# A change to a kernel

A Trainium2 kernel in raw Bass. Each change is traced through the code before it is run; then its result is given, and at the end why.

## The kernel

This version passes the check below. Parts that the changes do not touch are left out, as marked.

~~~python
import concourse.bass as bass
from concourse import mybir
# ... lines 3 to 9 stand in the diff
    P = 128
    B, S, D = x.shape
    NT = S // P
    TILES = B * NT
    DC = D // P
    DH = q_scale.shape[0]
    H = null_bias.shape[0]
    INNER = H * DH
    PAIRS = H // 2
    HALF = INNER // 2
    KVN = 2 * DH + H
    QUAD = 4
    TW = S + P
    SCALE, LN_EPS, L2_EPS = 8.0, 1e-5, 1e-12
# ... lines 24 to 30 stand in the diff
    with ctx:
        def sb(name, shape, dt=f32):
            return ctx.enter_context(nc.sbuf_tensor(name, shape, dt))
        def sem(name):
            return ctx.enter_context(nc.semaphore(name))
        wq_h, wq_l = sb("wq_h", [P, DC, INNER], f32r), sb("wq_l", [P, DC, INNER], f32r)
# ... lines 37 to 70 stand in the diff
        o_st, o_mv, o_ve, o_rs = sb("o_st", [P, 6]), sb("o_mv", [P, 2]), sb("o_ve", [P, 1]), sb("o_rs", [P, 1])
        g_norm_c, b2_c, v_null = sb("g_norm_c", [P, DC]), sb("b2_c", [H, 1]), sb("v_null", [P, 1])
        w2_sb, pos = sb("w2_sb", [P, DC, H]), sb("pos", [P, NT])
        s_st, s_mv, s_ve, s_rs = sb("s_st", [P, NT, 6]), sb("s_mv", [P, NT, 2]), sb("s_ve", [P, NT]), sb("s_rs", [P, NT])
        psum = [ctx.enter_context(nc.psum_tensor(f"bank{i}", [P, 512], f32)) for i in range(8)]
        score_bank, pT_bank, o_bank, m0, m1 = psum[0:SR], psum[SR:SR + 2], psum[5], psum[6], psum[7]
        x_loaded = [sem(f"x_loaded{i}") for i in range(4)]
        y_stored = [sem(f"y_stored{i}") for i in range(2)]
        mask_loaded = sem("mask_loaded")
        xT_made, kv_made, q_made, qT_made = sem("xT_made"), sem("kv_made"), sem("q_made"), sem("qT_made")
# ... lines 81 to 86 stand in the diff
        xTl_ready, norm2_done, norm2c_done, q_norm_done = sem("xTl_ready"), sem("norm2_done"), sem("norm2c_done"), sem("q_norm_done")
        k_norm_done, qTl_ready, kTl_ready, mask_ready = sem("k_norm_done"), sem("qTl_ready"), sem("kTl_ready"), sem("mask_ready")
        biased, null_d_done, den_done, rden_done = sem("biased"), sem("null_d_done"), sem("den_done"), sem("rden_done")
        pT_odd, oTl_ready = sem("pT_odd"), sem("oTl_ready")
        o_st_done, o_mv_done, o_ve_done, z_done, y_done = sem("o_st_done"), sem("o_mv_done"), sem("o_ve_done"), sem("z_done"), sem("y_done")
# ... lines 92 to 97 stand in the diff
        k_null_ve, k_null_rs, v_null_placed = sem("k_null_ve"), sem("k_null_rs"), sem("v_null_placed")
        mlp_link, mlp_ve, mlp_rs, mlp_affine = sem("mlp_link"), sem("mlp_ve"), sem("mlp_rs"), sem("mlp_affine")
        mlp_tanh, mlp_silu, hT_made, hT_ready, h2_made = sem("mlp_tanh"), sem("mlp_silu"), sem("hT_made"), sem("hT_ready"), sem("h2_made")
# ... lines 101 to 112 stand in the diff
        hT = probs[:, 16:20, :]
        mlp_h, mlp_w1, mlp_w0 = bias[:, 0:4, :], bias[:, 4:8, :], bias[:, 8, :]
        mlp_b, mlp_g = (bias[:, 9, :], bias[:, 11, :]), (bias[:, 10, :], bias[:, 12, :])
        tanh = [bias[:, 13 + i, :] for i in range(3)]
        block = ctx.enter_context(nc.Block())
        def need(eng, semaphore, value):
            if not isinstance(value, int) or value > 0:
                eng.wait_ge(semaphore, value)
# ... lines 121 to 124 left out
        def tile_of(b, j):
            return b * NT + j
        def real(b, j, offset=0):
            return not isinstance(b, int) or 0 <= b * NT + j + offset < TILES
        def where(b, j, offset):
            return b + (j + offset) // NT, (j + offset) % NT
# ... lines 131 to 143 left out
        def head_at(b, j, h, lag):
            off, hh = (h - lag) // H, (h - lag) % H
            bb, jj = where(b, j, off)
            return bb, jj, hh, real(b, j, off)
        def lo_half(eng, dst, src, hi):
            return eng.tensor_tensor(dst, src, hi.bitcast(f32), ALU.subtract)
        @block.sync
        def _(sp):
# ... lines 152 to 154 left out
            sp.dma_start(k_null, bcast(cond[0, :])).then_inc(dma_small, 16)
            sp.dma_start(qk_tmp[:, 0, :], bcast(q_scale)).then_inc(dma_small, 16)
            sp.dma_start(qk_tmp[:, 1, :], bcast(k_scale)).then_inc(dma_small, 16)
            for i in range(2):
                sp.dma_start(v_null[i * DH:(i + 1) * DH, :], cond[1, :].rearrange("(p a) -> p a", a=1)).then_inc(dma_small, 16)
# ... lines 160 to 167 left out
            sp.dma_start(wkv_f[:, :, 0:2 * DH], wkv.rearrange("(c p) n -> p c n", p=P)).then_inc(dma_wkv, 16)
# ... lines 169 to 172 left out
            sp.dma_start(table_dram, table).then_inc(table_stored, 16)
# ... lines 174 to 178 left out
            for i in range(4):
                hs = H // 4
                src = bass.AP(table_dram.tensor, i * hs * TW, [[1, P], [TW, hs], [1, S]])
                sp.dma_start(probs[:, i * hs:(i + 1) * hs, :], src).then_inc(table_back[i], 16)
            def step(b, j, h):
                if h == 0 and real(b, j, 3):
                    bb, jj = where(b, j, 3)
                    need_apart(sp, y_done, tile_of(bb, jj) - 4 + 1)
                    sp.dma_start(x_in[:, jj, :], x_v[bb, jj]).then_inc(x_loaded[jj], 16)
                if h == 0 and j == 2 and real(b, j, 2):
                    need_apart(sp, mask_ready, b + 1)
                    sp.dma_start(mask_u8[:], bcast(mask[b + 1, :])).then_inc(mask_loaded, 16)
                if h == H - 1 and real(b, j, -1):
                    bb, jj = where(b, j, -1)
                    need_apart(sp, y_done, tile_of(bb, jj) + 1)
# ... lines 194 to 198 left out
        def _(pe):
            pe.wait_ge(v_null_placed, 1)
            pe.wait_ge(dma_wout, 16)
            for p in range(PAIRS):
                last = nc.tensor.matmul(psum[7][0:H, :], v_null_sel[:, p, :], wout_stage[:, p, :], start=(p == 0), stop=(p == PAIRS - 1))
            last.then_inc(null_w_made, 1)
            pe.wait_ge(ident_made, 2)
            pe.wait_ge(dma_mlp, 7 * 16)
            for layer in range(2):
                pe.wait_ge(mlp_silu, NT * (layer + 1))
                if layer == 1:
                    pe.wait_ge(null_w_ready, 1)
                for c in range(DC):
                    for t in range(NT):
                        last = nc.tensor.transpose(psum[4 * layer + c][:, t * P:(t + 1) * P], mlp_h[:, t, c * P:(c + 1) * P], ident[:])
                    last.then_inc(hT_made, 1)
                pe.wait_ge(hT_ready, DC * (layer + 1))
                if layer == 0:
                    for t in range(NT):
                        for c in range(DC):
                            last = nc.tensor.matmul(psum[t][:], hT[:, c, t * P:(t + 1) * P], mlp_w1[:, c, :], start=(c == 0), stop=(c == DC - 1))
                        last.then_inc(h2_made, 1)
            for c in range(DC):
                last = nc.tensor.matmul(psum[0][0:H, :], w2_sb[:, c, :], hT[:, c, :], start=(c == 0), stop=(c == DC - 1))
            last.then_inc(table_made, 1)
            pe.wait_ge(table_ready, 1)
            for h in range(H):
                if h % 4 == 0:
                    pe.wait_ge(table_back[h // 4], 16)
                if h >= 8:
                    pe.wait_ge(bias_odd if h % 2 else bias_even, (h - 8) // 2 + 1)
                nc.tensor.matmul(psum[h % 8][:], flip[:], probs[:, h, :], start=True, stop=True).then_inc(flipped, 1)
# ... lines 231 to 236 stand in the diff
                return nc.tensor.matmul(dst, a_l, b_h, start=False, stop=last)
            def piece(b, j, h):
                up, (ub, uj) = real(b, j, 1), where(b, j, 1)
                U = tile_of(ub, uj)
                down, (ob, oj) = real(b, j, -1), where(b, j, -1)
# ... lines 242 to 283 stand in the diff
                    for p in range(PAIRS):
                        three(m1[:], oT_h[:, p, :], oT_l[:, p, :], wo_h[:, p, :], wo_l[:, p, :], p == 0, False)
                    nc.tensor.matmul(m1[:], null_pT[:], null_w[:], start=False, stop=True).then_inc(out_made, 1)
            def step(b, j, h):
                bb, jj, hh, there = head_at(b, j, h, LAG_T)
                if there:
                    s = tile_of(bb, jj) * H + hh
                    need(pe, scaled, tile_of(bb, jj) * PAIRS + hh // 2 + 1)
                    need(pe, pT_odd if hh % 2 else pT_even, tile_of(bb, jj) * PAIRS + hh // 2)
                    for k in range(jj + 1):
                        last = nc.tensor.transpose(pT_bank[hh % 2][:, k * P:(k + 1) * P], probs[:, hh, k * P:(k + 1) * P], ident[:])
                    last.then_inc(pT_made, 1)
                bb, jj, hh, there = head_at(b, j, h, LAG_V)
                if there and hh % 2:
                    T, m = tile_of(bb, jj), hh // 2
                    need(pe, pT_even, T * PAIRS + m + 1)
                    need(pe, pT_odd, T * PAIRS + m + 1)
                    if m == 0:
                        need(pe, v_copied, T + 1)
                    if m % 4 == 0:
                        need(pe, oTl_ready, 2 * T + m // 4)
                    c = (m % 4) * P
                    for k in range(jj + 1):
                        for i in range(2):
                            last = nc.tensor.matmul(o_bank[i * DH:(i + 1) * DH, c:c + P], v[:, k, :],
                                                    probs[:, TR + (hh - 1 + i) % PR, k * P:(k + 1) * P],
                                                    start=(k == 0), stop=(k == jj))
                    last.then_inc(pv_made, 1)
                piece(b, j, h)
                if real(b, j):
                    T, n = tile_of(b, j), (j + 1) * P
# ... lines 315 to 329 stand in the diff
            for t in range(NT):
                act.wait_ge(mlp_affine, t + 1)
                if t == 3:
                    act.wait_ge(mlp_silu, 1)
                nc.scalar.activation(tanh[t % 3], mlp_h[:, t, :], ACT.Tanh, scale=0.5).then_inc(mlp_tanh, 1)
            act.wait_ge(dma_wq, 16)
            act.wait_ge(dma_small, 9 * 16)
            for c in range(DC):
                nc.scalar.activation(wq_h[:, c, :], wq_stage[:, c, :], ACT.Copy, scale=g_norm_c[:, c:c + 1]).then_inc(wqh_made, 1)
            for layer in range(2):
                for c in range(DC):
                    act.wait_ge(hT_made, DC * layer + c + 1)
                    if layer == 1 and c == 0:
                        act.wait_ge(h2_made, NT)
                    nc.scalar.activation(hT[:, c, :], psum[4 * layer + c][:], ACT.Copy, scale=0.5).then_inc(hT_ready, 1)
                if layer == 0:
# ... lines 346 to 354 stand in the diff
                        act.wait_ge(mlp_affine, NT + t + 1)
                        act.wait_ge(mlp_silu, t + (2 if t < 3 else NT + 1 - 3))
                        nc.scalar.activation(tanh[(t + 1) % 3], mlp_h[:, t, :], ACT.Tanh, scale=0.5).then_inc(mlp_tanh, 1)
            for h in range(0, H, 2):
                act.wait_ge(flipped, h + 1)
                nc.scalar.activation(bias[:, h, :], psum[h % 8][:], ACT.Copy).then_inc(bias_even, 1)
            def step(b, j, h):
                bb, jj, hh, there = head_at(b, j, h, LAG_T)
                if there and hh % 2 == 0:
                    T = tile_of(bb, jj)
                    need(act, pT_made, T * H + hh + 1)
                    need(act, pv_made, T * PAIRS + hh // 2 - PR // 2 + 1)
                    n = (jj + 1) * P
                    nc.scalar.activation(probs[:, TR + hh % PR, 0:n], pT_bank[0][:, 0:n], ACT.Copy).then_inc(pT_even, 1)
                up, (ub, uj) = real(b, j, 1), where(b, j, 1)
# ... lines 370 to 395 stand in the diff
                        O = tile_of(ob, oj)
# ... lines 397 to 412 stand in the diff
                    nc.scalar.activation(probs[:, h, 0:n], probs[:, h, 0:n], ACT.Exp, bias=neg_max[:, j % 2, h:h + 1],
                                         scale=-1.0, accum_out=sums[:, j % 2, h:h + 1]).then_inc(exp_done, 1)
                    if h % QUAD == QUAD - 1:
                        q = slice(h - QUAD + 1, h + 1)
                        need(act, null_d_done, T * QUAD + h // QUAD + 1)
                        nc.scalar.activation(null_e[:, j % 2, q], null_d[:, j % 2, q], ACT.Exp).then_inc(null_e_done, 1)
            run(act, step)
        @block.vector
        def _(dve):
            linked = [0]
            def link(ins):
                linked[0] += 1
                ins.then_inc(mlp_link, 1)
                dve.wait_ge(mlp_link, linked[0])
            dve.wait_ge(dma_small, 9 * 16)
            dve.wait_ge(zeroed, 1)
            for i in range(2):
                rows = slice(i * DH, (i + 1) * DH)
                flat = v_null_sel.rearrange("p a h -> p (a h)")
                link(nc.vector.tensor_copy(flat[rows, i:i + (PAIRS - 1) * (H + 2) + 1:H + 2], v_null[rows, :].to_broadcast([DH, PAIRS])))
            link(nc.vector.tensor_scalar(neg_null_bias[:], neg_null_bias[:], -1.0, None, ALU.mult))
            link(nc.vector.scalar_tensor_tensor(qk_scale[:], qk_tmp[:, 0, :], SCALE, qk_tmp[:, 1, :], ALU.mult, ALU.mult))
            nc.vector.tensor_tensor(k_null_sq, k_null, k_null, ALU.mult).then_inc(v_null_placed, 1)
            dve.wait_ge(v_null_placed, 1)
            link(nc.vector.tensor_reduce(norm2[:, 0, 0:1], k_null_sq, AX.X, ALU.add))
            nc.vector.tensor_scalar(norm2c[:, 0, 0:1], norm2[:, 0, 0:1], L2_EPS ** 2, None, ALU.max).then_inc(k_null_ve, 1)
            def layer_norm(layer):
                for t in range(NT):
                    link(nc.vector.bn_stats(s_st[:, t, :], mlp_h[:, t, :]))
                    link(nc.vector.bn_aggr(s_mv[:, t, :], s_st[:, t, :]))
                nc.vector.tensor_scalar(s_ve[:], s_mv[:, :, 1], LN_EPS, None, ALU.add).then_inc(mlp_ve, 1)
                dve.wait_ge(mlp_rs, layer + 1)
                for t in range(NT):
                    link(nc.vector.tensor_scalar(mlp_h[:, t, :], mlp_h[:, t, :], s_mv[:, t, 0:1], s_rs[:, t:t + 1], ALU.subtract, ALU.mult))
                    nc.vector.tensor_tensor(mlp_h[:, t, :], mlp_h[:, t, :], mlp_g[layer], ALU.mult).then_inc(mlp_affine, 1)
                for t in range(NT):
                    dve.wait_ge(mlp_tanh, NT * layer + t + 1)
                    nc.vector.scalar_tensor_tensor(mlp_h[:, t, :], tanh[(t + layer) % 3], 1.0, mlp_h[:, t, :], ALU.add, ALU.mult).then_inc(mlp_silu, 1)
            dve.wait_ge(dma_mlp, 7 * 16)
            dve.wait_ge(pos_made, 1)
            for t in range(NT):
                link(nc.vector.scalar_tensor_tensor(mlp_h[:, t, :], mlp_w0, pos[:, t:t + 1], mlp_b[0], ALU.mult, ALU.add))
            layer_norm(0)
            dve.wait_ge(k_null_rs, 1)
# ... lines 457 to 463 stand in the diff
                dve.wait_ge(wk_null, c + 1)
# ... lines 465 to 470 stand in the diff
            layer_norm(1)
            dve.wait_ge(woh_made, 1)
            lo_half(nc.vector, wo_l[:].rearrange("p c n -> p (c n)"), wout_stage.rearrange("p c n -> p (c n)"),
                    wo_h[:].rearrange("p c n -> p (c n)")).then_inc(dve_staged, 1)
            dve.wait_ge(table_made, 1)
            nc.vector.memset(table[:, S:TW], MASKED).then_inc(table_tail, 1)
            nc.vector.tensor_scalar(table[:, 0:S], psum[0][0:H, :], b2_c[:], None, ALU.add).then_inc(table_ready, 1)
            dve.wait_ge(wkh_made, DC)
            for c in range(DC):
                last = nc.vector.scalar_tensor_tensor(wk_l[:, c, :], wkv_f[:, c, :], g_norm_c[:, c:c + 1], wk_h[:, c, :], ALU.mult, ALU.subtract)
            last.then_inc(dve_staged, 1)
            for h in range(1, H, 2):
                dve.wait_ge(flipped, h + 1)
                nc.vector.tensor_copy(bias[:, h, :], psum[h % 8][:]).then_inc(bias_odd, 1)
            def step(b, j, h):
                bb, jj, hh, there = head_at(b, j, h, LAG_T)
                if there and hh % 2:
                    T = tile_of(bb, jj)
                    need(dve, pT_made, T * H + hh + 1)
                    need(dve, pv_made, T * PAIRS + hh // 2 - PR // 2 + 1)
                    n = (jj + 1) * P
                    nc.vector.tensor_copy(probs[:, TR + hh % PR, 0:n], pT_bank[1][:, 0:n]).then_inc(pT_odd, 1)
                up, (ub, uj) = real(b, j, 1), where(b, j, 1)
# ... lines 494 to 527 stand in the diff
                        need(dve, oTh_ready, 2 * tile_of(ob, oj) + grp + 1)
                        lo_half(nc.vector, oT_l[:, grp * 4:grp * 4 + 4, :].rearrange("p c n -> p (c n)"), o_bank[:],
                                oT_h[:, grp * 4:grp * 4 + 4, :].rearrange("p c n -> p (c n)")).then_inc(oTl_ready, 1)
                if real(b, j, 2):
                    lb, lj = where(b, j, 2)
                    L = tile_of(lb, lj)
# ... lines 534 to 540 left out
                    if h == 13:
                        need(dve, x_rs_done, L + 1)
                        need(dve, xT_made, L)
                        nc.vector.tensor_scalar(x_norm[:], x_in[:, lj, :], x_mv[:, 0:1], x_rs[:], ALU.subtract, ALU.mult).then_inc(x_norm_done, 1)
                ob, oj = where(b, j, -1)
                O = tile_of(ob, oj)
                if real(b, j, -1) and h == OUT_AT + 1:
                    need(dve, out_made, O + 1)
                    nc.vector.bn_stats(o_st[:], m1[:]).then_inc(o_st_done, 1)
                    need_apart(dve, o_st_done, O + 1)
                    nc.vector.bn_aggr(o_mv[:], o_st[:]).then_inc(o_mv_done, 1)
                    need(dve, o_mv_done, O + 1)
                    nc.vector.tensor_scalar(o_ve[:], o_mv[:, 1:2], LN_EPS, None, ALU.add).then_inc(o_ve_done, 1)
# ... lines 554 to 566 stand in the diff
                        need(dve, neg_null_s_done, T + 1)
                    need(dve, scores_made, T * H + h + 1)
                    need_apart(dve, pT_made, (T - 1) * H + h + 1)
                    nc.vector.tensor_tensor_reduce(out=probs[:, h, 0:n], in0=score_bank[(j * H + h) % SR][:, 0:n],
                                                   in1=bias[:, h, S - n:S], scale=-1.0,
                                                   scalar=neg_null_s[:, j % 2, h:h + 1], op0=ALU.add, op1=ALU.min,
                                                   accum_out=neg_max[:, j % 2, h:h + 1]).then_inc(biased, 1)
                    if h % QUAD == QUAD - 1:
                        q = slice(h - QUAD + 1, h + 1)
                        need(dve, biased, T * H + h + 1)
                        nc.vector.tensor_tensor(null_d[:, j % 2, q], neg_max[:, j % 2, q], neg_null_s[:, j % 2, q], ALU.subtract).then_inc(null_d_done, 1)
                qb, qj, qh, there = head_at(b, j, h, 1)
                if there and h % QUAD == 0:
                    Q = tile_of(qb, qj) * 4 + qh // QUAD
                    q = slice(qh - QUAD + 1, qh + 1)
                    need(dve, null_e_done, Q + 1)
                    nc.vector.tensor_tensor(den[:, qj % 2, q], sums[:, qj % 2, q], null_e[:, qj % 2, q], ALU.add).then_inc(den_done, 1)
                    need(dve, den_done, Q + 1)
                    nc.vector.reciprocal(rden[:, qj % 2, q], den[:, qj % 2, q]).then_inc(rden_done, 1)
                if real(b, j, -1) and h == OUT_AT + 2:
                    need(dve, z_done, O + 1)
                    need(dve, o_rs_done, O + 1)
                    nc.vector.scalar_tensor_tensor(y[:, oj % 2, :], y[:, oj % 2, :], o_rs[:], x_in[:, oj, :], ALU.mult, ALU.add).then_inc(y_done, 1)
            run(dve, step)
        @block.gpsimd
        def _(pool):
            nc.gpsimd.memset(v_null_sel, 0.0).then_inc(zeroed, 1)
# ... lines 594 to 603 stand in the diff
                                    pattern=[[1, P]], channel_multiplier=1).then_inc(ident_made, 1)
            pool.wait_ge(k_null_ve, 1)
            nc.gpsimd.tensor_tensor(rnorm[:, 0, 0:1], norm2c[:, 0, 0:1], neg_half[:, 0:1], ALU.pow).then_inc(k_null_rs, 1)
            for layer in range(2):
                pool.wait_ge(mlp_ve, layer + 1)
                nc.gpsimd.tensor_tensor(s_rs[:], s_ve[:], neg_half[:, 0:NT], ALU.pow).then_inc(mlp_rs, 1)
            def step(b, j, h):
                qb, qj, qh, there = head_at(b, j, h, 1)
                if there and h % QUAD == 0:
                    T, n = tile_of(qb, qj), (qj + 1) * P
                    need(pool, rden_done, T * 4 + qh // QUAD + 1)
                    for i in range(2):
                        lo = qh - 3 + 2 * i
                        nc.gpsimd.tensor_tensor(probs[:, lo:lo + 2, 0:n], probs[:, lo:lo + 2, 0:n],
                                                rden[:, qj % 2, lo:lo + 2].unsqueeze(2).to_broadcast([P, 2, n]), ALU.mult).then_inc(scaled, 1)
# ... lines 619 to 628 stand in the diff
                    need(pool, rnorm_done, U + 1)
                    nc.gpsimd.tensor_tensor(null_s[:], kv[:, uj % 2, 2 * DH:KVN], rnorm[:, uj % 2, 0:H], ALU.mult).then_inc(null_s_done, 1)
                    need(pool, null_s_done, U + 1)
                    nc.gpsimd.tensor_tensor(neg_null_s[:, uj % 2, :], neg_null_bias[:], null_s[:], ALU.subtract).then_inc(neg_null_s_done, 1)
                if real(b, j) and h == 10:
                    T = tile_of(b, j)
                    if j == 0:
                        need(pool, pv_made, T * PAIRS)
                    need_apart(pool, kv_copied, T + 1)
                    nc.gpsimd.tensor_copy(v[:, j, :], kv[:, j % 2, DH:2 * DH]).then_inc(v_copied, 1)
                if real(b, j, 2) and h == 11:
                    lb, lj = where(b, j, 2)
                    need(pool, x_ve_done, tile_of(lb, lj) + 1)
                    nc.gpsimd.tensor_tensor(x_rs[:], x_ve[:], neg_half[:, 0:1], ALU.pow).then_inc(x_rs_done, 1)
                if real(b, j, -1) and h == OUT_AT + 1:
                    ob, oj = where(b, j, -1)
                    need(pool, o_ve_done, tile_of(ob, oj) + 1)
# ... lines 646 to 650 left out
def kernel(**inputs):
# ... lines 652 to 656 left out
    for name in _INS:
        a = np.ascontiguousarray(inputs[name])
        if a.dtype == np.bool_:
            a = a.view(np.uint8)
        arrays[f"in_{name}"] = a
        args.append(nc.dram_tensor(f"in_{name}", a.shape, mybir.dt.from_np(a.dtype), kind="ExternalInput").ap())
    S, H = inputs['x'].shape[1], inputs['L0_cond_null_attn_bias'].shape[0]
    args.append(nc.dram_tensor("bias_table", (H, S + 128), mybir.dt.float32, kind="Internal").ap())
    args.append(nc.dram_tensor("out", inputs['x'].shape, mybir.dt.float32, kind="ExternalOutput").ap())
# ... lines 666 to 668 left out
~~~

## The check

Each version is built for the chip and then run in the instruction-level simulator with its race detector on. The run must end, and the outputs must be finite and agree with the reference within bounds. A version can fail by a data race, a semaphore race, a deadlock, NaN or inf, wrong values, a read of memory that it has not written, or a refusal by the build. The simulator fills memory that was never written with NaN and refuses most reads of bytes that still belong to an earlier tile.

## Change 1, to the kernel above

~~~diff
--- before.py
+++ after.py
@@ -3,7 +3,7 @@
 from contextlib import ExitStack
 def cond_attention_kernel(nc, x, cond, mask, g_norm, wq, wkv, q_scale, k_scale, null_bias,
                           w0, b0, g0, w1, b1, g1, w2, b2, wout, g_out, table_dram, out):
-    f32, f32r, bf16, u8 = mybir.dt.float32, mybir.dt.float32r, mybir.dt.bfloat16, mybir.dt.uint8
+    f32, f32r, u8 = mybir.dt.float32, mybir.dt.float32r, mybir.dt.uint8
     ALU = mybir.AluOpType
     ACT = mybir.ActivationFunctionType
     AX = mybir.AxisListType
@@ -24,7 +24,10 @@
     MASKED = -1.5e38
     LAG_T, LAG_V = 8, 10
     TR, PR, SR = 16, 4, 3
-    X_AT, KV_AT, Q0_AT, Q1_AT, QT0_AT, P0T_AT, QT1_AT, OUT_AT, KT_AT = 0, 2, 4, 5, 10, 11, 12, 13, 14
+    X_AT, KV_AT, Q_AT, NULL_AT, OUT_AT, KT_AT = 0, 2, (5, 6), 9, 11, 13
+    NORM_AT = Q_AT[1] + 3
+    QT_AT = (12, 15, 1, 3)
+    QT_TILE = tuple(1 if at > QT_AT[3] else 0 for at in QT_AT)
     x_v = x.rearrange("b (t p) d -> b t p d", p=P)
     out_v = out.rearrange("b (t p) d -> b t p d", p=P)
     ctx = ExitStack()
@@ -37,34 +40,34 @@
         wk_h, wk_l = sb("wk_h", [P, DC, KVN], f32r), sb("wk_l", [P, DC, KVN], f32r)
         wo_h, wo_l = sb("wo_h", [P, PAIRS, D], f32r), sb("wo_l", [P, PAIRS, D], f32r)
         bias = sb("bias", [P, H, S])
-        null_w = sb("null_w", [H, D])
+        null_w = sb("null_w", [96, D], f32r)
         ident, flip = sb("ident", [P, P]), sb("flip", [P, P])
         g_out_b = sb("g_out_b", [P, D])
         qk_scale = sb("qk_scale", [P, DH])
         neg_null_bias = sb("neg_null_bias", [P, H])
         neg_half = sb("neg_half", [P, H + 1])
-        ones64 = sb("ones64", [P, P], bf16)
         x_in = sb("x_in", [P, 4, D])
         x_norm = sb("x_norm", [P, D])
         xT_h, xT_l = sb("xT_h", [P, DC, P], f32r), sb("xT_l", [P, DC, P], f32r)
         kv = sb("kv", [P, 2, KVN])
-        squares = sb("squares", [P, 2, HALF])
+        q_raw = sb("q_raw", [P, INNER])
+        k_squares = sb("k_squares", [P, DH])
         norm2 = sb("norm2", [P, 2, H + 1])
         norm2c = sb("norm2c", [P, 2, H + 1])
         rnorm = sb("rnorm", [P, 2, H + 1])
-        q_norm = sb("q_norm", [P, INNER])
+        q_norm = sb("q_norm", [P, H // 2, 2, DH])
         k_norm = sb("k_norm", [P, 2, DH])
         null_s = sb("null_s", [P, H])
         neg_null_s = sb("neg_null_s", [P, 2, H])
-        qT_h, qT_l = sb("qT_h", [P, 2, PAIRS, P], f32r), sb("qT_l", [P, 2, PAIRS, P], f32r)
-        kT_h, kT_l = sb("kT_h", [P, S], f32r), sb("kT_l", [P, S], f32r)
+        q_hh, q_l1 = sb("q_hh", [P, H, P], f32r), sb("q_l1", [P, H, P], f32r)
+        k_hl, k_hm, k_h = sb("k_hl", [P, S], f32r), sb("k_hm", [P, S], f32r), sb("k_h", [P, P], f32r)
         v = sb("v", [P, NT, DH])
-        mask_u8, mask_b = sb("mask_u8", [P, S], u8), sb("mask_b", [P, S], bf16)
+        mask_u8 = sb("mask_u8", [P, S], u8)
         probs = sb("probs", [P, TR + PR, S])
         neg_max, sums, null_e = sb("neg_max", [P, 2, H]), sb("sums", [P, 2, H]), sb("null_e", [P, 2, H])
         null_d, den, rden = sb("null_d", [P, 2, H]), sb("den", [P, 2, H]), sb("rden", [P, 2, H])
-        null_p = sb("null_p", [P, 2, H])
-        null_pT = sb("null_pT", [H, P])
+        null_p = sb("null_p", [P, 2, 3, 32])
+        null_pT = sb("null_pT", [96, P], f32r)
         oT_h, oT_l = sb("oT_h", [P, PAIRS, P], f32r), sb("oT_l", [P, PAIRS, P], f32r)
         y = sb("y", [P, 2, D])
         x_st, x_mv, x_ve, x_rs = sb("x_st", [P, 6]), sb("x_mv", [P, 2]), sb("x_ve", [P, 1]), sb("x_rs", [P, 1])
@@ -81,6 +84,7 @@
         kT_made, null_pT_made, out_made = sem("kT_made"), sem("null_pT_made"), sem("out_made")
         scores_made, pT_made, pv_made = sem("scores_made"), sem("pT_made"), sem("pv_made")
         xTh_ready, kv_copied, k_sq, q_sq = sem("xTh_ready"), sem("kv_copied"), sem("k_sq"), sem("q_sq")
+        q_copied = sem("q_copied")
         qTh_ready, kTh_ready, null_pT_ready = sem("qTh_ready"), sem("kTh_ready"), sem("null_pT_ready")
         exp_done, null_e_done, pT_even, oTh_ready = sem("exp_done"), sem("null_e_done"), sem("pT_even"), sem("oTh_ready")
         x_st_done, x_mv_done, x_ve_done, x_norm_done = sem("x_st_done"), sem("x_mv_done"), sem("x_ve_done"), sem("x_norm_done")
@@ -92,6 +96,7 @@
         x_rs_done, rnorm_done, null_s_done, neg_null_s_done = sem("x_rs_done"), sem("rnorm_done"), sem("null_s_done"), sem("neg_null_s_done")
         scaled, null_p_done, v_copied, o_rs_done = sem("scaled"), sem("null_p_done"), sem("v_copied"), sem("o_rs_done")
         passed = sem("passed")
+        null_pT_hi = sem("null_pT_hi")
         dma_wq, dma_wout, dma_wkv, dma_small, dma_mlp = sem("dma_wq"), sem("dma_wout"), sem("dma_wkv"), sem("dma_small"), sem("dma_mlp")
         table_stored, table_back = sem("table_stored"), [sem(f"table_back{i}") for i in range(4)]
         zeroed, table_tail, ident_made, pos_made = sem("zeroed"), sem("table_tail"), sem("ident_made"), sem("pos_made")
@@ -101,12 +106,15 @@
         wqh_made, wkh_made, woh_made, wk_null = sem("wqh_made"), sem("wkh_made"), sem("woh_made"), sem("wk_null")
         dve_staged = sem("dve_staged")
         null_w_made, null_w_ready = sem("null_w_made"), sem("null_w_ready")
+        null_w_hi, null_w_lo = sem("null_w_hi"), sem("null_w_lo")
         table_made, table_ready = sem("table_made"), sem("table_ready")
         flipped, bias_even, bias_odd = sem("flipped"), sem("bias_even"), sem("bias_odd")
-        v_null_sel = q_norm[:, 0:PAIRS * H].rearrange("p (a h) -> p a h", a=PAIRS)
-        k_null, k_null_sq = q_norm[:, 512:512 + DH], q_norm[:, 576:576 + DH]
-        qk_tmp = q_norm[:, 640:640 + 2 * DH].rearrange("p (a d) -> p a d", a=2)
-        table = squares[0:H].rearrange("p a n -> p (a n)")[:, 0:TW]
+        q_norm_flat = q_norm[:].rearrange("p a b d -> p (a b d)")
+        v_null_sel = q_norm_flat[:, 0:PAIRS * H].rearrange("p (a h) -> p a h", a=PAIRS)
+        k_null, k_null_sq = q_norm_flat[:, 512:512 + DH], q_norm_flat[:, 576:576 + DH]
+        qk_tmp = q_norm_flat[:, 640:640 + 2 * DH].rearrange("p (a d) -> p a d", a=2)
+        table = q_raw[0:H, 0:TW]
+        null_w_tmp = x_norm[0:H, :]
         wkv_f = y[:].rearrange("p a n -> p (a n)")[:, 0:DC * KVN].rearrange("p (c n) -> p c n", c=DC)
         wq_stage = probs[:, 0:8, :].rearrange("p (c a) n -> p c (a n)", c=DC)
         wout_stage = probs[:, 8:16, :]
@@ -231,6 +239,8 @@
             pe.wait_ge(bias_even, H // 2)
             pe.wait_ge(bias_odd, H // 2)
             pe.wait_ge(dve_staged, 3)
+            pe.wait_ge(null_w_ready, 1)
+            pe.wait_ge(zeroed, 7)
             def three(dst, a_h, a_l, b_h, b_l, first, last):
                 nc.tensor.matmul(dst, a_h, b_h, start=first, stop=False)
                 nc.tensor.matmul(dst, a_h, b_l, start=False, stop=False)
@@ -242,42 +252,47 @@
                 O = tile_of(ob, oj)
                 if h == X_AT and up:
                     need(pe, x_norm_done, U + 1)
-                    need(pe, kTl_ready, U)
+                    need(pe, z_done, U - 2)
                     for c in range(DC):
-                        last = nc.tensor.transpose(m0[:, c * P:(c + 1) * P], x_norm[:, c * P:(c + 1) * P], ident[:])
+                        last = nc.tensor.transpose(m1[:, c * P:(c + 1) * P], x_norm[:, c * P:(c + 1) * P], ident[:])
                     last.then_inc(xT_made, 1)
                 if h == KV_AT and up:
                     need(pe, xTl_ready, U + 1)
-                    need(pe, z_done, U - 2)
                     for c in range(DC):
                         last = three(m1[:, 0:KVN], xT_h[:, c, :], xT_l[:, c, :], wk_h[:, c, :], wk_l[:, c, :], c == 0, c == DC - 1)
                     last.then_inc(kv_made, 1)
-                for half, at, bank in ((0, Q0_AT, m0), (1, Q1_AT, m1)):
-                    if h == at and up:
+                for half, bank in ((0, m0), (1, m1)):
+                    if h == Q_AT[half] and up:
                         if half:
                             need(pe, kv_copied, U + 1)
+                        else:
+                            need(pe, qTl_ready, 4 * U)
                         cols = slice(half * HALF, (half + 1) * HALF)
                         for c in range(DC):
                             last = three(bank[:], xT_h[:, c, :], xT_l[:, c, :], wq_h[:, c, cols], wq_l[:, c, cols], c == 0, c == DC - 1)
                         last.then_inc(q_made, 1)
-                for half, at in ((0, QT0_AT), (1, QT1_AT)):
-                    if h == at and up:
-                        need(pe, q_norm_done, 2 * U + 2)
-                        if half:
-                            need(pe, qTl_ready, 2 * U + 1)
-                        for i in range(PAIRS // 2):
-                            c = half * HALF + i * P
-                            last = nc.tensor.transpose(m0[:, i * P:(i + 1) * P], q_norm[:, c:c + P], ident[:])
+                for i in range(4):
+                    if h == QT_AT[i] and real(b, j, QT_TILE[i]):
+                        V = tile_of(*where(b, j, QT_TILE[i]))
+                        need(pe, q_norm_done, 2 * V + i // 2 + 1)
+                        if i == 0:
+                            need(pe, norm2_done, 2 * V + 1)
+                        elif i == 1:
+                            need(pe, kTl_ready, V + 1)
+                        else:
+                            need(pe, qTl_ready, 4 * V + i)
+                        for k in range(4):
+                            last = nc.tensor.transpose(m0[:, k * P:(k + 1) * P], q_norm[:, (i % 2) * 4 + k].rearrange("p a d -> p (a d)"), ident[:])
                         last.then_inc(qT_made, 1)
                 if h == KT_AT and up:
                     need(pe, k_norm_done, U + 1)
-                    need(pe, qTl_ready, 2 * U + 2)
+                    need(pe, qTl_ready, 4 * U + 1)
                     nc.tensor.transpose(m0[:, 0:P], k_norm[:].rearrange("p a d -> p (a d)"), ident[:]).then_inc(kT_made, 1)
-                if h == P0T_AT and down:
+                if h == NULL_AT and down:
                     need(pe, null_p_done, 4 * O + 4)
                     if up:
-                        need(pe, q_norm_done, 2 * U + 2)
-                    nc.tensor.transpose(m1[0:H, 0:P], null_p[:, oj % 2, :], ident[:]).then_inc(null_pT_made, 1)
+                        need(pe, norm2_done, 2 * U + 2)
+                    nc.tensor.transpose(m1[0:96, 0:P], null_p[:, oj % 2].rearrange("p a h -> p (a h)"), ident[:]).then_inc(null_pT_made, 1)
                 if h == OUT_AT and down:
                     need(pe, null_pT_ready, O + 1)
                     need(pe, oTl_ready, 2 * O + 2)
@@ -315,15 +330,13 @@
                     if h == 0:
                         need(pe, kTl_ready, T + 1)
                         need(pe, mask_ready, b + 1)
-                    if h % 8 == 0:
-                        need(pe, qTl_ready, 2 * T + h // 8 + 1)
+                    if h % QUAD == 0:
+                        need(pe, qTl_ready, 4 * T + h // QUAD + 1)
                     before = ring_before(j * H + h, SR)
                     need(pe, biased, b * NT * H + before + 1)
                     bank = score_bank[(j * H + h) % SR]
-                    rows = slice((h % 2) * DH, (h % 2 + 1) * DH)
-                    nc.tensor.matmul(bank[:, 0:n], ones64[rows, :], mask_b[rows, 0:n], start=True, stop=False)
-                    three(bank[:, 0:n], qT_h[rows, j % 2, h // 2, :], qT_l[rows, j % 2, h // 2, :],
-                          kT_h[rows, 0:n], kT_l[rows, 0:n], False, True).then_inc(scores_made, 1)
+                    nc.tensor.matmul(bank[:, 0:n], q_hh[:, h, :], k_hl[:, 0:n], start=True, stop=False)
+                    nc.tensor.matmul(bank[:, 0:n], q_l1[:, h, :], k_hm[:, 0:n], start=False, stop=True).then_inc(scores_made, 1)
             run(pe, step)
         @block.scalar
         def _(act):
@@ -346,9 +359,13 @@
                     act.wait_ge(dma_wout, 16)
                     nc.scalar.activation(wo_h[:].rearrange("p c n -> p (c n)"), wout_stage.rearrange("p c n -> p (c n)"), ACT.Copy).then_inc(woh_made, 1)
                     act.wait_ge(null_w_made, 1)
-                    nc.scalar.activation(null_w[:], psum[7][0:H, :], ACT.Copy).then_inc(null_w_ready, 1)
+                    act.wait_ge(zeroed, 7)
+                    for i in range(2):
+                        nc.scalar.activation(null_w[32 * i:32 * i + H, :], psum[7][0:H, :], ACT.Copy).then_inc(null_w_hi, 1)
                     act.wait_ge(wk_null, DC)
                     act.wait_ge(dma_wkv, 16)
+                    act.wait_ge(null_w_lo, 1)
+                    nc.scalar.activation(null_w[64:64 + H, :], null_w_tmp, ACT.Copy).then_inc(null_w_ready, 1)
                     for c in range(DC):
                         nc.scalar.activation(wk_h[:, c, :], wkv_f[:, c, :], ACT.Copy, scale=g_norm_c[:, c:c + 1]).then_inc(wkh_made, 1)
                     for t in range(NT):
@@ -370,26 +387,27 @@
                 U = tile_of(ub, uj)
                 if up and h == X_AT + 1:
                     need(act, xT_made, U + 1)
-                    nc.scalar.activation(xT_h[:].rearrange("p c n -> p (c n)"), m0[:], ACT.Copy).then_inc(xTh_ready, 1)
+                    nc.scalar.activation(xT_h[:].rearrange("p c n -> p (c n)"), m1[:], ACT.Copy).then_inc(xTh_ready, 1)
                 if up and h == KV_AT + 1:
                     need(act, kv_made, U + 1)
                     need(act, v_copied, U - 1)
                     nc.scalar.activation(kv[:, uj % 2, :], m1[:, 0:KVN], ACT.Copy).then_inc(kv_copied, 1)
                     need(act, kv_copied, U + 1)
-                    nc.scalar.activation(squares[:, 0, 0:DH], kv[:, uj % 2, 0:DH], ACT.Square,
+                    nc.scalar.activation(k_squares[:], kv[:, uj % 2, 0:DH], ACT.Square,
                                          accum_out=norm2[:, uj % 2, H:H + 1]).then_inc(k_sq, 1)
-                for half, at, bank in ((0, Q0_AT, m0), (1, Q1_AT, m1)):
-                    if up and h == at + 1:
+                for half, bank in ((0, m0), (1, m1)):
+                    if up and h == Q_AT[half] + 1:
                         need(act, q_made, 2 * U + half + 1)
-                        need(act, norm2_done, 2 * U + half - 1)
-                        if half == 0:
-                            need(act, k_sq, U + 1)
-                        nc.scalar.activation(squares[:, half, :], bank[:], ACT.Square).then_inc(q_sq, 1)
-                for half, at in ((0, QT0_AT), (1, QT1_AT)):
-                    if up and h == at + 1:
-                        need(act, qT_made, 2 * U + half + 1)
-                        need(act, scores_made, (U - 1) * H)
-                        nc.scalar.activation(qT_h[:, uj % 2, half * 4:half * 4 + 4, :].rearrange("p c n -> p (c n)"), m0[:], ACT.Copy).then_inc(qTh_ready, 1)
+                        need(act, q_norm_done, 2 * U)
+                        nc.scalar.activation(q_raw[:, half * HALF:(half + 1) * HALF], bank[:], ACT.Copy).then_inc(q_copied, 1)
+                        need(act, q_copied, 2 * U + half + 1)
+                        nc.scalar.activation(bank[:], bank[:], ACT.Square).then_inc(q_sq, 1)
+                for i in range(4):
+                    if h == (QT_AT[i] + 1) % H and real(b, j, QT_TILE[i] - (QT_AT[i] == H - 1)):
+                        V = tile_of(*where(b, j, QT_TILE[i] - (QT_AT[i] == H - 1)))
+                        need(act, qT_made, 4 * V + i + 1)
+                        need(act, scores_made, (V - 1) * H + 4 * i + 4)
+                        nc.scalar.activation(q_hh[:, 4 * i:4 * i + 4, :].rearrange("p c n -> p (c n)"), m0[:], ACT.Copy).then_inc(qTh_ready, 1)
                 for grp, at in ((0, 2), (1, 10)):
                     if real(b, j, -1) and h == at:
                         ob, oj = where(b, j, -1)
@@ -397,16 +415,18 @@
                         need(act, pv_made, O * PAIRS + 4 * grp + 4)
                         need(act, out_made, O)
                         nc.scalar.activation(oT_h[:, grp * 4:grp * 4 + 4, :].rearrange("p c n -> p (c n)"), o_bank[:], ACT.Copy).then_inc(oTh_ready, 1)
-                if real(b, j, -1) and h == P0T_AT + 1:
+                if real(b, j, -1) and h == NULL_AT + 1:
                     ob, oj = where(b, j, -1)
                     need(act, null_pT_made, tile_of(ob, oj) + 1)
                     need(act, out_made, tile_of(ob, oj))
-                    nc.scalar.activation(null_pT[:], m1[0:H, 0:P], ACT.Copy).then_inc(null_pT_ready, 1)
+                    nc.scalar.activation(null_pT[:], m1[0:96, 0:P], ACT.Copy).then_inc(null_pT_hi, 1)
                 if up and h == KT_AT + 1:
                     need(act, kT_made, U + 1)
                     if uj == 0:
                         need(act, scores_made, U * H)
-                    nc.scalar.activation(kT_h[:, uj * P:(uj + 1) * P], m0[:, 0:P], ACT.Copy).then_inc(kTh_ready, 1)
+                    nc.scalar.activation(k_h[:], m0[:, 0:P], ACT.Copy)
+                    nc.scalar.activation(k_hm[0:DH, uj * P:(uj + 1) * P], m0[0:DH, 0:P], ACT.Copy)
+                    nc.scalar.activation(k_hl[0:DH, uj * P:(uj + 1) * P], m0[0:DH, 0:P], ACT.Copy).then_inc(kTh_ready, 1)
                 if real(b, j):
                     T, n = tile_of(b, j), (j + 1) * P
                     need(act, biased, T * H + h + 1)
@@ -457,7 +477,7 @@
             link(nc.vector.scalar_tensor_tensor(k_null, k_null, rnorm[:, 0, 0:1], qk_scale[:], ALU.mult, ALU.mult))
             dve.wait_ge(dma_wq, 16)
             for c in range(DC):
-                both = squares[:].rearrange("p a n -> p (a n)").rearrange("p (h d) -> p h d", d=DH)
+                both = q_raw[:].rearrange("p (h d) -> p h d", d=DH)
                 link(nc.vector.tensor_tensor(both, wq_stage[:, c, :].rearrange("p (h d) -> p h d", d=DH),
                                              k_null.unsqueeze(1).to_broadcast([P, H, DH]), ALU.mult))
                 nc.vector.tensor_reduce(wkv_f[:, c, 2 * DH:KVN], both, AX.X, ALU.add).then_inc(wk_null, 1)
@@ -465,6 +485,8 @@
                 dve.wait_ge(wqh_made, c + 1)
                 last = nc.vector.scalar_tensor_tensor(wq_l[:, c, :], wq_stage[:, c, :], g_norm_c[:, c:c + 1], wq_h[:, c, :], ALU.mult, ALU.subtract)
             last.then_inc(dve_staged, 1)
+            dve.wait_ge(null_w_hi, 2)
+            lo_half(nc.vector, null_w_tmp, psum[7][0:H, :], null_w[0:H, :]).then_inc(null_w_lo, 1)
             for t in range(NT):
                 dve.wait_ge(h2_made, t + 1)
                 link(nc.vector.tensor_tensor(mlp_h[:, t, :], psum[t][:], mlp_b[1], ALU.add))
@@ -494,34 +516,43 @@
                 U = tile_of(ub, uj)
                 if up and h == X_AT + 1:
                     need(dve, xTh_ready, U + 1)
-                    lo_half(nc.vector, xT_l[:].rearrange("p c n -> p (c n)"), m0[:], xT_h[:].rearrange("p c n -> p (c n)")).then_inc(xTl_ready, 1)
-                for half, at in ((0, Q0_AT), (1, Q1_AT)):
-                    if up and h == at + 2:
+                    lo_half(nc.vector, xT_l[:].rearrange("p c n -> p (c n)"), m1[:], xT_h[:].rearrange("p c n -> p (c n)")).then_inc(xTl_ready, 1)
+                for half, bank in ((0, m0), (1, m1)):
+                    if up and h == Q_AT[half] + 2:
                         need(dve, q_sq, 2 * U + half + 1)
                         nc.vector.tensor_reduce(norm2[:, uj % 2, half * 8:half * 8 + 8],
-                                                squares[:, half, :].rearrange("p (a d) -> p a d", d=DH),
+                                                bank[:].rearrange("p (a d) -> p a d", d=DH),
                                                 AX.X, ALU.add).then_inc(norm2_done, 1)
-                if up and h == Q1_AT + 2:
+                if up and h == Q_AT[1] + 2:
                     need(dve, norm2_done, 2 * U + 2)
                     need(dve, k_sq, U + 1)
                     nc.vector.tensor_scalar(norm2c[:, uj % 2, :], norm2[:, uj % 2, :], L2_EPS ** 2, None, ALU.max).then_inc(norm2c_done, 1)
-                if up and h == QT0_AT - 1:
+                def norm_queries(V, vj, half):
+                    r = rnorm[:, vj % 2, half * 8:half * 8 + 8]
+                    for i in range(2):
+                        last = nc.vector.tensor_tensor(q_norm[:, :, i, :],
+                                                       q_raw[:, half * HALF:(half + 1) * HALF].rearrange("p (a d) -> p a d", d=DH),
+                                                       r.unsqueeze(2).to_broadcast([P, 8, DH]), ALU.mult)
+                    last.then_inc(q_norm_done, 1)
+                if up and h == NORM_AT:
                     need(dve, rnorm_done, U + 1)
-                    need(dve, qT_made, 2 * U)
-                    for half, bank in ((0, m0), (1, m1)):
-                        r = rnorm[:, uj % 2, half * 8:half * 8 + 8].unsqueeze(2).to_broadcast([P, 8, DH])
-                        nc.vector.tensor_tensor(q_norm[:, half * HALF:(half + 1) * HALF].rearrange("p (a d) -> p a d", d=DH),
-                                                bank[:].rearrange("p (a d) -> p a d", d=DH), r, ALU.mult).then_inc(q_norm_done, 1)
+                    need(dve, qT_made, 4 * U)
+                    norm_queries(U, uj, 0)
                     need(dve, kT_made, U)
                     need(dve, kv_copied, U + 1)
                     nc.vector.scalar_tensor_tensor(k_norm[:], kv[:, uj % 2, 0:DH].unsqueeze(1).to_broadcast([P, 2, DH]),
                                                    rnorm[:, uj % 2, H:H + 1], qk_scale[:].unsqueeze(1).to_broadcast([P, 2, DH]),
                                                    ALU.mult, ALU.mult).then_inc(k_norm_done, 1)
-                for half, at in ((0, QT0_AT), (1, QT1_AT)):
-                    if up and h == at + 1:
-                        need(dve, qTh_ready, 2 * U + half + 1)
-                        lo_half(nc.vector, qT_l[:, uj % 2, half * 4:half * 4 + 4, :].rearrange("p c n -> p (c n)"), m0[:],
-                                qT_h[:, uj % 2, half * 4:half * 4 + 4, :].rearrange("p c n -> p (c n)")).then_inc(qTl_ready, 1)
+                for i in range(4):
+                    late = QT_AT[i] == H - 1
+                    if h == (QT_AT[i] + 1) % H and real(b, j, QT_TILE[i] - late):
+                        vb, vj = where(b, j, QT_TILE[i] - late)
+                        V = tile_of(vb, vj)
+                        need(dve, qTh_ready, 4 * V + i + 1)
+                        lo_half(nc.vector, q_l1[0:DH, 4 * i:4 * i + 4, :].rearrange("p c n -> p (c n)"), m0[0:DH, :],
+                                q_hh[0:DH, 4 * i:4 * i + 4, :].rearrange("p c n -> p (c n)")).then_inc(qTl_ready, 1)
+                        if i == 1:
+                            norm_queries(V, vj, 1)
                 for grp, at in ((0, 2), (1, 10)):
                     if real(b, j, -1) and h == at:
                         ob, oj = where(b, j, -1)
@@ -554,13 +585,17 @@
                 if real(b, j, -1) and h == OUT_AT + 2:
                     need(dve, y_stored[oj % 2], 16 * (ob * (NT // 2) + oj // 2))
                     nc.vector.scalar_tensor_tensor(y[:, oj % 2, :], m1[:], o_mv[:, 0:1], g_out_b[:], ALU.subtract, ALU.mult).then_inc(z_done, 1)
+                if real(b, j, -1) and h == NULL_AT + 1:
+                    ob, oj = where(b, j, -1)
+                    need(dve, null_pT_hi, tile_of(ob, oj) + 1)
+                    lo_half(nc.vector, null_pT[32:64, :], m1[32:64, 0:P], null_pT[32:64, :]).then_inc(null_pT_ready, 1)
                 if up and h == KT_AT + 1:
                     if uj == 0:
                         need(dve, mask_loaded, 16 * (ub + 1))
                         need(dve, scores_made, U * H)
-                        nc.vector.tensor_scalar(mask_b[:], mask_u8[:], 1.0, -MASKED, ALU.subtract, ALU.mult).then_inc(mask_ready, 1)
+                        nc.vector.tensor_scalar(k_hm[DH:P, :], mask_u8[DH:P, :], 1.0, -MASKED, ALU.subtract, ALU.mult).then_inc(mask_ready, 1)
                     need(dve, kTh_ready, U + 1)
-                    lo_half(nc.vector, kT_l[:, uj * P:(uj + 1) * P], m0[:, 0:P], kT_h[:, uj * P:(uj + 1) * P]).then_inc(kTl_ready, 1)
+                    lo_half(nc.vector, k_hl[DH:P, uj * P:(uj + 1) * P], m0[DH:P, 0:P], k_h[DH:P, :]).then_inc(kTl_ready, 1)
                 if real(b, j):
                     T, n = tile_of(b, j), (j + 1) * P
                     if h == 0:
@@ -594,10 +629,12 @@
             nc.gpsimd.memset(ident[:], 0.0).then_inc(zeroed, 1)
             nc.gpsimd.memset(flip[:], 0.0).then_inc(zeroed, 1)
             nc.gpsimd.memset(neg_half[:], -0.5).then_inc(zeroed, 1)
-            nc.gpsimd.memset(ones64[:], 1.0 / DH).then_inc(zeroed, 1)
+            nc.gpsimd.memset(q_l1[DH:P], 1.0 / DH).then_inc(zeroed, 1)
+            nc.gpsimd.memset(null_p[:], 0.0).then_inc(zeroed, 1)
+            nc.gpsimd.memset(null_w[:].bitcast(f32), 0.0).then_inc(zeroed, 1)
             nc.gpsimd.iota(pos[:], pattern=[[-P, NT]], base=S - 1, channel_multiplier=-1,
                            allow_small_or_imprecise_dtypes=True).then_inc(pos_made, 1)
-            pool.wait_ge(zeroed, 5)
+            pool.wait_ge(zeroed, 7)
             nc.gpsimd.affine_select(out=ident[:], in_=ident[:], compare_op=ALU.not_equal, fill=1.0, base=0,
                                     pattern=[[-1, P]], channel_multiplier=1).then_inc(ident_made, 1)
             nc.gpsimd.affine_select(out=flip[:], in_=flip[:], compare_op=ALU.not_equal, fill=1.0, base=1 - P,
@@ -619,10 +656,11 @@
                         if i == 0:
                             q = slice(qh - 3, qh + 1)
                             need(pool, null_pT_made, T - 1)
-                            nc.gpsimd.tensor_tensor(null_p[:, qj % 2, q], null_e[:, qj % 2, q], rden[:, qj % 2, q], ALU.mult).then_inc(null_p_done, 1)
+                            nc.gpsimd.tensor_tensor(null_p[:, qj % 2, :, q], null_e[:, qj % 2, q].unsqueeze(1).to_broadcast([P, 3, QUAD]),
+                                                    rden[:, qj % 2, q].unsqueeze(1).to_broadcast([P, 3, QUAD]), ALU.mult).then_inc(null_p_done, 1)
                 up, (ub, uj) = real(b, j, 1), where(b, j, 1)
                 U = tile_of(ub, uj)
-                if up and h == Q1_AT + 2:
+                if up and h == Q_AT[1] + 2:
                     need(pool, norm2c_done, U + 1)
                     nc.gpsimd.tensor_tensor(rnorm[:, uj % 2, :], norm2c[:, uj % 2, :], neg_half[:], ALU.pow).then_inc(rnorm_done, 1)
                     need(pool, kv_copied, U + 1)
~~~

### Trace

1. The diff in order:
- Constants: bf16 goes; `KT_AT` 14 to 13, `Q_AT = (5, 6)`, `NULL_AT = 9`, `OUT_AT = 11`, `QT_AT = (12, 15, 1, 3)`, `QT_TILE` = (1, 1, 0, 0).
- Buffers: `null_w`/`null_pT` grow to 96 rows in f32r; `q_raw`, `k_squares`, `q_hh`, `q_l1`, `k_hl`, `k_hm`, `k_h` are new; `q_norm` becomes [P, 8, 2, DH]; `squares`, `qT_*`, `kT_*`, `mask_b`, `ones64` go.
- Semaphores: `q_copied`, `null_pT_hi`, `null_w_hi`, `null_w_lo`. Aliases move to `q_norm_flat`, `q_raw`, `x_norm`.
- PE: x transposes move to `m1`; four q transposes into `m0`; null transpose of 96 columns; a score is now two matmuls.
- ACT: `null_w` copies, `q_raw` copy and in-place square, four `q_hh` copies, three k copies.
- DVE: `null_w_tmp`, `norm_queries`, low halves, null low half, mask into `k_hm[DH:P]`.
- Pool: three new memsets, `zeroed` total 7, `null_p` written three times.

2. Score arithmetic. Each head stands twice in `q_norm`, so the transpose gives q on rows 0-63 and 64-127. `q_hh` against `k_hl` (k high, k low) gives qh·kh + qh·kl. `q_l1` (q low, 1/64) against `k_hm` (k high, mask) gives ql·kh plus 64 rows of mask/64. The algebra matches the old form.

3. Null path. `null_pT` rows are hi, lo, hi; `null_w` rows are hi, hi, lo. The products are hi·hi + lo·hi + hi·lo. Columns 16 to 31 of each `null_p` block are zeroed by the memset, and the unwritten rows of `null_w` by `memset(null_w[:].bitcast(f32), 0.0)`. ACT waits `zeroed, 7` before `null_w`; seven memsets are counted with `v_null_sel`. Those bytes have a writer before the first read.

4. Does setup deadlock over `null_w_lo`? DVE increments it after `wait_ge(null_w_hi, 2)`, and ACT gives both `null_w_hi` before waiting for `wk_null` and `null_w_lo`. DVE's `wk_null` loop is earlier in DVE's order. PE reuses bank 7 in layer 1 only after `null_w_ready`, so DVE's read is past. This closes.

5. `m1` at `X_AT`. PE waits `x_norm_done, U + 1` and `z_done, U - 2`. For U = 1 the earlier user is the square of tile 0, read by DVE's reduce at h = 8; `x_norm_done` = 2 comes from DVE at h = 13 of the same step. For U = 3, `z_done` 1 covers O = 0. The Trainium skill says VectorE's queue is strict FIFO, and the later waited increment lies behind the read. The bank is free.

6. Does `q_raw` get overwritten before half 1 is normalised? ACT at h = 6 waits `q_norm_done, 2 * U`, both halves of U - 1; the second half comes at h = 0 of that tile. `q_norm` is overwritten with half 1 only after `qTh_ready, 4V + 2`, which follows `qT_made` 4V + 2. This is ordered.

7. The `m0` chain. Order for U: Q0 at 5, i = 0 at 12, kT at 13, i = 1 at 15, then i = 2 and 3 at 1 and 3 of the next step. Since kT sits between i = 0 and i = 1, the second transpose must wait for kT's readers:
`elif i == 1: need(pe, kTl_ready, V + 1)`, at h = 15 with V = U.
So at PE's step 15 of tile T = U - 1 the queue stops until DVE's `kTl_ready` reaches U + 1.

8. Who gives `kTl_ready` U + 1, and after what? DVE at h = `KT_AT + 1` = 14 does:
`if uj == 0: ... need(dve, scores_made, U * H)` before the mask write, then `need(dve, kTh_ready, U + 1)`, then the low half with `kTl_ready`.
ACT likewise has `if uj == 0: need(act, scores_made, U * H)` before its `k_hm` and `k_hl` copies, and `kTh_ready` follows it. For uj = 0, U * H means every head of tile U - 1, head 15 included.

9. Can PE have issued head 15 by then? In PE's `step`, `piece(b, j, h)` stands ahead of the score block. At h = 15 the i == 1 wait is inside `piece`, and head 15's matmul with `scores_made` comes afterwards on the same queue.
- U = 0 (step before the first tile): U * H = 0, so neither engine waits. It passes.
- U = 1, 2, 3: uj is 1, 2, 3, so the `uj == 0` waits are absent. They pass.
- U = 4 (T = 3, j = 3): with H = 16, `scores_made` stands at 3·16 + 15 = 63 when PE enters `piece` at h = 15. DVE and ACT wait for 64. PE waits for `kTl_ready` = 5; only DVE gives it.

10. Could another increment break this? `scores_made` is incremented only by PE's second score matmul. `kTl_ready` comes only from the DVE line in the KT block. Before the change the KT block had `KT_AT = 14`, DVE waited at h = 15 and PE met `kTl_ready` no earlier than the next tile, so head 15's score was already out. Moving kT one head earlier is harmless alone; the new i == 1 wait ahead of score 15 closes the ring.

11. Does the ring need a second batch? `uj == 0` with U > 0 needs B ≥ 2. The printed lines speak for it: `mask[b + 1, :]`, a reload behind `scores_made, U * H`, and thresholds that admit a symbolic `b`. NT = 4 follows from the four `x_in` slots with `x_in[:, jj, :]`. The value of B itself is not printed.

12. Remaining places, briefly. `q_hh` for V waits `scores_made, (V - 1) * H + 4 * i + 4`; at i = 0 (h = 13) that asks for heads 0 to 3, long issued. `k_h` is single-buffered, but kT of U waits `qTl_ready, 4U + 1`, behind DVE's read of `k_h` for U - 1. The in-place square waits `q_copied`. No earlier fault shows.

13. Weighing. The riskiest other places, a 96-row f32r operand and a bitcast memset, show no fault in the printed lines. The ring between PE at head 15, and DVE and ACT at head 14, occurs on every schedule once a second batch begins. The forecast is a run that stops at the first batch boundary, PE waiting on `kTl_ready` while DVE and ACT wait on `scores_made`.

Verdict before the run: it deadlocks (chance of passing: 5 in 100).

### Result

The version was refused by the build.

~~~text
AssertionError: memset: ap has dtype dt.float32r, which MEMSET cannot write (the compiler back end fails NEFF generation with NCC_IXCG864, an ISA check); memset a float32 bitcast of the access pattern instead, ap.bitcast(dt.float32), which fills it with the constant's float32 bits (a float32r matmul truncates the low 12 mantissa bits of whatever the tile holds)
  line 704, in kernel: cond_attention_kernel(nc, *args)
  line 626, in cond_attention_kernel: @block.gpsimd
  line 632, in _: nc.gpsimd.memset(q_l1[DH:P], 1.0 / DH).then_inc(zeroed, 1)
~~~

## Trying a fix

The message says that a memset was handed an access pattern of dtype float32r, which MEMSET cannot write. Its last frame is line 632, `nc.gpsimd.memset(q_l1[DH:P], 1.0 / DH)`. The change declares `q_l1` as f32r and replaces the memset of the bf16 `ones64` by this one, so that line set it off; the build stops before anything runs. The repair has to give MEMSET a float32 view of the same bytes. The constant is 1/64, a power of two, so truncating the low 12 mantissa bits leaves it exact. Of the other printed memsets, `null_w` already has its bitcast, while `null_p`, `ident`, `flip` and `neg_half` are declared f32 by default. `v_null_sel` and `table` are views of the f32 buffers `q_norm` and `q_raw`. No second place needs mending.

~~~diff
--- before.py
+++ after.py
@@ -630,5 +630,5 @@
             nc.gpsimd.memset(flip[:], 0.0).then_inc(zeroed, 1)
             nc.gpsimd.memset(neg_half[:], -0.5).then_inc(zeroed, 1)
-            nc.gpsimd.memset(q_l1[DH:P], 1.0 / DH).then_inc(zeroed, 1)
+            nc.gpsimd.memset(q_l1[DH:P].bitcast(f32), 1.0 / DH).then_inc(zeroed, 1)
             nc.gpsimd.memset(null_p[:], 0.0).then_inc(zeroed, 1)
             nc.gpsimd.memset(null_w[:].bitcast(f32), 0.0).then_inc(zeroed, 1)
~~~

The float32 view satisfies MEMSET, fills the same 64 rows and leaves the `zeroed` total at 7, so the build should get past this line. The patch brings no new ordering. The ring of trace steps 7 to 10 is untouched: at tile 3, head 15, PE waits for `kTl_ready` 5 while DVE and ACT wait for `scores_made` 64. With a second batch, which is likely, the run now shows that deadlock, and this outweighs the build repair. Chance of passing: 7 in 100.

The patched version failed with a data race.

~~~text
RaceCondition: Serialization hazard (Pool instruction with Q7 core 4 writing SBUF partitions 64-79 then Pool instruction with Q7 core 0 writing SBUF partitions 64-79): the earlier instruction is Pool instruction #8 and engine Pool is only synchronized with Pool instructions through #4 when the current instruction issues; two Q7 cores both reading, or both writing, the same 16 SBUF partitions at the same time can corrupt data and hang the Pool engine (seen on trn2 hardware). Make the Pool engine wait for the earlier instruction's completion before it issues the current one.
Earlier instruction:
I-8176 :  PL Memset out=[dt.float32@neg_half_set:[[17, 128], [1, 17]]] mode=Const constant=3204448256  update:S[zeroed]++1
Current instruction:
I-8177 :  PL Memset out=[dt.float32@q_l1_set+131072:[[2048, 64], [1, 2048]]] mode=Const constant=1015021568  update:S[zeroed]++1
~~~

### A second try, on top of the first

The first try's cause was right: the dtype refusal is gone, and a fault that it hid now shows. Pool's Q7 cores are counted from the operand's start partition. The memset of `neg_half` starts at partition 0, so core 4 writes partitions 64-79; the one of `q_l1[DH:P]` starts at 64, so core 0 writes them, with no wait between. The memset of `null_p` behind it would bring core 4 back. The change set this off with `q_l1[DH:P]`; `ones64` started at 0. The repair must align the cores or wait on both sides. Filling all of `q_l1` aligns them, and DVE overwrites rows 0-63 before PE reads them. Trace step 9's ring also needs curing: the i = 1 transposes must follow head 15's score, so they move from head 15 to head 0 of the tile itself.

~~~diff
--- before.py
+++ after.py
@@ -27,5 +27,5 @@
     X_AT, KV_AT, Q_AT, NULL_AT, OUT_AT, KT_AT = 0, 2, (5, 6), 9, 11, 13
     NORM_AT = Q_AT[1] + 3
-    QT_AT = (12, 15, 1, 3)
+    QT_AT = (12, 0, 1, 3)
     QT_TILE = tuple(1 if at > QT_AT[3] else 0 for at in QT_AT)
     x_v = x.rearrange("b (t p) d -> b t p d", p=P)
@@ -630,5 +630,5 @@
             nc.gpsimd.memset(flip[:], 0.0).then_inc(zeroed, 1)
             nc.gpsimd.memset(neg_half[:], -0.5).then_inc(zeroed, 1)
-            nc.gpsimd.memset(q_l1[DH:P].bitcast(f32), 1.0 / DH).then_inc(zeroed, 1)
+            nc.gpsimd.memset(q_l1[:].bitcast(f32), 1.0 / DH).then_inc(zeroed, 1)
             nc.gpsimd.memset(null_p[:], 0.0).then_inc(zeroed, 1)
             nc.gpsimd.memset(null_w[:].bitcast(f32), 0.0).then_inc(zeroed, 1)
~~~

Pool's memsets now all start at partition 0, and the `zeroed` total stays 7. DVE's first low half follows ACT's wait for `zeroed` 7, so it cannot meet the fill. With `QT_AT[1]` = 0, `QT_TILE` gives 0, PE issues score 64 before the `kTl_ready` wait, and `norm_queries` for half 1 moves to head 1. There i = 2 waits for it ahead of score 1, while DVE needs only PE's head 0 work. A hidden race or the left-out `run` remains the risk. Chance of passing: 66 in 100.

The patched version passed the check.

The run confirms that dtype and core alignment now pass; the patched version was not run on a chip. The ring's cure was never tested alone, and no run showed the ring. Both cures keep the change. The fill writes rows 0-63 needlessly, and the i = 1 transposes lose their place beside head 15. Try 2's "must align the cores or wait on both sides" is too narrow: DVE could write the constant. Its "DVE needs only PE's head 0 work" is false: at head 1 DVE first waits for `pT_made` of head 9 of the tile before, which PE transposes in its own head 1 step. That transpose stands ahead of `piece`, so no ring follows.

## Why change 1 failed

MEMSET cannot write a float32r access pattern; the rule comes from the builder's message. A float32 bitcast gives it the same bytes. Before the change the constant had its own bf16 buffer, whose dtype and start at partition 0 protected it from both refusals.

The second run adds a rule. The Trainium skill, under "GPSIMD Engine Reference", says that consecutive Pool instructions are no barrier between Q7 cores. Two memsets whose operands start at different partitions need a wait when different cores reach the same 16 partitions.

The trace in hindsight. Step 3 counted seven `zeroed` increments, the `q_l1` memset among them, and asked only about counts and first writers. Step 2 used the 1/64 rows without looking at the line that makes them. Step 13 named the bitcast memset as a risk and missed its bare neighbour, though `sb("q_l1", [P, H, P], f32r)` beside `null_w[:].bitcast(f32)` showed the difference. No step compared the start partitions of the Pool memsets, which the second run refused.

No run reached the ring of steps 7 to 10. Its count of 63 against 64 at U = 4 recounts correctly, given a second batch, whose existence is not printed. The patched version does not have it: `QT_AT = (12, 0, 1, 3)` puts the i == 1 wait at head 0 of the tile itself, after head 15's score of the tile before. A build refusal comes before any deadlock at run time, so the close of step 12, that no earlier fault shows, and the forecast in step 13 of a run that stops at the first batch boundary are both false.

To carry over. When a change moves a constant fill into another buffer, check two things of each memset's operand: its declared dtype, since a float32r one needs a float32 bitcast, and on Pool its start partition, since a fill that starts elsewhere than its neighbours can put other Q7 cores on the same partitions. Where it does, give the fills the same start, put waits around it, or let another engine write it.
